# A change to a kernel

A Trainium2 kernel in raw Bass. Each change is traced through the code before it is run; then its result is given, and at the end why.

## The inputs

From the reference program:

~~~python
kernel_name = 'mk_sandwich_d1_jaxref_r4_e4b3e1'
~~~

The reference program's inputs, by name, type and shape:

~~~text
L0_attn_x: float32 [8, 512, 256]
L0_attn_W_qkv: float32 [768, 256]
L0_attn_W_o: float32 [256, 256]
L0_attn_W_LTM: float32 [16, 16, 16]
L0_attn_V_gs: float32 [16]
L0_attn_V_T0: float32 [16]
L0_attn_beta_tau: float32 [16]
L0_attn_beta_gm: float32 [16]
L0_attn_C_ch: float32 [16]
L0_attn_gamma: float32 [16]
L0_attn_alpha_ppd: float32 [1]
L0_attn_IC_threshold: float32 [1]
L0_ffn_W_fc: float32 [1024, 256]
L0_ffn_W_proj: float32 [256, 1024]
~~~

## The kernel

This version passes the check below. Parts that the changes do not touch are left out, as marked.

~~~python
from contextlib import ExitStack
import numpy as np
import concourse.bass as bass
from concourse import mybir
F32 = mybir.dt.float32
F32R = mybir.dt.float32r
ALU = mybir.AluOpType
ACT = mybir.ActivationFunctionType
AX = mybir.AxisListType
B, L, D, H, DK, F = 8, 512, 256, 16, 16, 1024
P = 128
KT = D // P
HALVES = KT
HH = H // HALVES
TILES = L // P
FT = F // P
# ... lines 17 to 24 stand in the diff
    mem, spikes = np.float32(0), 0
    for _ in range(STEPS):
        reset = np.float32(mem - np.float32(THRESHOLD) > 0)
        mem = np.float32(np.float32(BETA) * mem + y) - reset * np.float32(THRESHOLD)
        spikes += int(mem - np.float32(THRESHOLD) > 0)
    return spikes
def spike_drives():
    out = []
    for k in range(1, STEPS + 1):
        low, high = np.float32(0), np.float32(2)
        while np.nextafter(low, high, dtype=np.float32) < high:
            mid = np.float32((low + high) / 2)
            low, high = (mid, high) if spike_count(mid) < k else (low, mid)
        out.append(float(low))
    return out
DRIVES = spike_drives()
def step_features(s):
    j = s % HS
    first = j // 2 + 8 * (j % 2)
    return s // HS, (first, first + 4)
def build(nc, x, w_qkv, w_o, w_fc, w_proj, w_ltm, head_params, shared_params, ident, head_mask, pick, out):
    ctx = ExitStack()
    with ctx:
        def sb(name, shape, dt=F32):
            return ctx.enter_context(nc.sbuf_tensor(name, shape, dt))
        def ps(name, shape):
            return ctx.enter_context(nc.psum_tensor(name, shape, F32))
        def sem(name):
# ... lines 53 to 60 stand in the diff
        mean_sb = sb("mean_sb", [P, HH])
        wt = sb("wt", [P, HALVES * DK])
        hp = sb("hp", [P, 6, HALVES])
        shp = sb("shp", [P, 2])
        vn = sb("vn", [P, HALVES * DK])
        absv, zt, goc, marg, signm, sp_v, t0, t1, t2 = (
            sb(name, [P, HALVES * DK]) for name in "absv zt goc marg signm sp_v t0 t1 t2".split())
        gvt = sb("gvt", [P, HALVES])
        rch = sb("rch", [P, HALVES])
        ret = sb("ret", [P, HALVES * DK])
        coef = sb("coef", [P, HALVES * DK])
        wblk = sb("wblk", [P, HALVES, DK, HH])
        summer = sb("summer", [P, HALVES, 4, GRP, 4 * HH])
        eps_sb = sb("eps_sb", [P, 2])
        ksum = sb("ksum", [P, KT, H])
        stats = [sb(f"stats{i}", [P, TILES, 6]) for i in range(4)]
        moments = [sb(f"moments{i}", [P, 3, TILES]) for i in range(4)]
        dev = [sb(f"dev{i}", [P, TILES]) for i in range(4)]
# ... lines 79 to 84 stand in the diff
        kdev = sb("kdev", [P, TILES * HH])
        krd = sb("krd", [P, TILES * HH])
        krx = sb("krx", [P, TILES * HH, DK])
        kf = sb("kf", [P, HALVES, L])
        qf = sb("qf", [P, HALVES, L])
        vf = sb("vf", [P, L])
        vh = sb("vh", [P, HALVES, L], F32R)
        vl = sb("vl", [P, HALVES, L], F32R)
        hebb = sb("hebb", [P, 2, 2, L])
        state = sb("state", [P, NS, 2, L])
        prod = sb("prod", [P, NZ, 2, L])
        yt = sb("yt", [P, HALVES, L])
# ... lines 97 to 127 stand in the diff
        def run(eng, iteration):
            iteration(0, True, False, False, True)
            iteration(1, True, True, False, True)
# ... lines 131 to 135 left out
        def tokens(u):
            return slice(u * P, (u + 1) * P)
        def by_tile(a, b):
            return a[bass.ds(b * L, L), :].rearrange("(u p) d -> p u d", p=P)
        PASSES = ((0, 0), (0, 1), (1, 0))
        block = ctx.enter_context(nc.Block())
        @block.sync
        def _(sp):
            sp.dma_start(xa[:, :, :], by_tile(x, 0)).then_inc(S["x_in"], 16)
            sp.dma_start(ident_sb[:, :], ident).then_inc(S["tables_in"], 16)
            sp.dma_start(wqkv_raw, w_qkv.rearrange("(t p) n -> p t n", p=P)).then_inc(S["tables_in"], 16)
            sp.dma_start(mask_sb[:, :], head_mask).then_inc(S["tables_in"], 16)
            sp.dma_start(wt[:, :], w_ltm).then_inc(S["params_in"], 16)
            sp.dma_start(hp[:, :, :], head_params).then_inc(S["params_in"], 16)
# ... lines 150 to 156 stand in the diff
                    sp.dma_start(xa[:, :, :], by_tile(x, g + 1)).then_inc(S["x_in"], 16)
                if two_before:
                    sp.wait_ge(S["res_done"], at(g - 1))
                    sp.dma_start(by_tile(out, g - 2), x1k[:, :, :]).then_inc(S["out_done"], 16)
                if before:
                    if not two_before: sp.wait_ge(S["x1_done"], at(g))
                    sp.wait_ge(S["out_done"], at(16 * (g - 1)))
                    sp.dma_start(x1k[:, :, :], x1[:, :, :]).then_inc(S["keep_done"], 16)
                if now:
                    if not two_before: sp.wait_ge(S["n3_done"], at(TILES * g))
                    sp.wait_ge(S["keep_done"], at(16 * g))
                    sp.dma_start(x1[:, :, :], by_tile(x, g)).then_inc(S["again_in"], 16)
            run(sp, iteration)
            sp.wait_ge(S["out_done"], at(16 * B))
        @block.tensor
# ... lines 172 to 178 stand in the diff
                last.then_inc(S["xt_turned"], 1)
            def project(b, first_col, done):
                for t in range(KT):
                    for i, j in PASSES:
                        last = pe.matmul(p_a[:, :], wqkv_s[:, i, t, first_col:first_col + P], xt[:, j, t, :],
                                         start=(t == i == j == 0), stop=(t == KT - 1 and i == 1))
                last.then_inc(S[done], 1)
            def project_k(b, half):
                pe.wait_ge(S["xt_low"], at(KT * (b + 1)))
                pe.wait_ge(S["k_done"], at(2 * b + half))
                project(b, D + half * P, "k_proj")
            def project_v(b, half):
                pe.wait_ge(S["k_dev"], at(2 * b + half + 1))
                project(b, 2 * D + half * P, "v_proj")
            def project_q(b, half):
                pe.wait_ge(S["v_done"], at(2 * b + half + 1))
                project(b, half * P, "q_proj")
            def key_variance(b, half):
                pe.wait_ge(S["k_sq"], at(2 * b + half + 1))
                for u in range(TILES):
                    last = pe.matmul(p_a[:, u * HH:(u + 1) * HH], ksq[:, u * P:(u + 1) * P], mean_sb[:, :],
                                     start=True, stop=True)
                last.then_inc(S["k_var"], 1)
            def key_scale(b, half):
                pe.wait_ge(S["k_spread"], at(2 * b + half + 1))
                pe.wait_ge(S["q_done"], at(2 * b + half + 1))
                for u in range(TILES):
                    scale = krx[:, u * HH:(u + 1) * HH, :].rearrange("p h e -> p (h e)")
                    last = pe.transpose(p_a[:, tokens(u)], scale, ident_sb[:, :])
                last.then_inc(S["k_scale"], 1)
            def replicate(b, s):
                half, features = step_features(s)
                pe.wait_ge(S["hebb_done"], at(SLOTS * b + s - 1))
                if s % HS == 0:
                    pe.wait_ge(S["v_low"], at(2 * b + half + 1))
                for i, d in enumerate(features):
                    pe.matmul(p_rep[s % 2][:, i, :], pick_sb[:, d, :], vh[:, half, :], start=True, stop=False)
                    last = pe.matmul(p_rep[s % 2][:, i, :], pick_sb[:, d, :], vl[:, half, :], start=False, stop=True)
                last.then_inc(S["rep_done"], 1)
# ... lines 218 to 271 stand in the diff
            turn_x(0, 0)
            turn_x(0, 1)
            pe.wait_ge(S["qkv_low"], 1)
            project_k(0, 0)
            key_variance(0, 0)
            project_v(0, 0)
            project_q(0, 0)
            key_scale(0, 0)
            pe.wait_ge(S["weights_in"], 48)
# ... lines 281 to 322 stand in the diff
            act.wait_ge(S["setup_ready"], 1)
            nc.scalar.activation(zt[:, :], absv[:, :], ACT.Exp, scale=-1.0).then_inc(S["setup_exp"], 1)
            act.wait_ge(S["setup_ready"], 2)
            nc.scalar.activation(ret[:, :], goc[:, :], ACT.Exp, scale=-1.0)
            nc.scalar.activation(signm[:, :], marg[:, :], ACT.Tanh).then_inc(S["setup_exp"], 1)
            def deviation(n, b):
                act.wait_ge(S[f"n{n}_var"], at(b + 1))
                eps = eps_sb[:, 1:2] if n == 4 else eps_sb[:, 0:1]
                nc.scalar.activation(dev[n - 1][:, :], moments[n - 1][:, 2, :], ACT.Sqrt, bias=eps,
                                     scale=1.0 / D).then_inc(S[f"n{n}_dev"], 1)
            def norm(n, b, src, dst, used, count):
                act.wait_ge(S[f"n{n}_step"], at(2 * (b + 1)))
                act.wait_ge(S[used], at(count))
                for u in range(TILES):
                    nc.scalar.activation(dst[:, u, :], src[:, u, :], ACT.Identity, scale=rdev[n - 1][:, u:u + 1],
                                         bias=nmr[n - 1][:, u:u + 1]).then_inc(S[f"n{n}_done"], 1)
            def copy(src, dst, ready, count, done):
                act.wait_ge(S[ready], at(count))
# ... lines 341 to 349 stand in the diff
                nc.scalar.copy(kc[:, :], p_a[:, :])
                nc.scalar.activation(ksq[:, :], p_a[:, :], ACT.Square).then_inc(S["k_sq"], 1)
            def key_deviation(b, half):
                act.wait_ge(S["k_var"], at(2 * b + half + 1))
                nc.scalar.activation(kdev[:, :], p_a[:, 0:TILES * HH], ACT.Sqrt, bias=eps_sb[:, 0:1]).then_inc(
                    S["k_dev"], 1)
            def copy_v(b, half):
                act.wait_ge(S["v_low"], at(2 * b + half))
                copy(p_a[:, :], vf[:, :], "v_proj", 2 * b + half + 1, "v_done")
                copy(vf[:, :], vh[:, half, :], "v_done", 2 * b + half + 1, "v_high")
            def copy_q(b, half):
                act.wait_ge(S["prod_done"], at(SLOTS * (b - 1) + HS * (half + 1)))
# ... lines 362 to 431 stand in the diff
            v = nc.vector
            steps = [0]
            def step(ins):
# ... lines 435 to 437 left out
            def statistics(n, b, src, ready, count):
                dve.wait_ge(S[ready], at(count))
                dve.wait_ge(S[f"n{n}_var"], at(b))
                for u in range(TILES):
                    last = v.bn_stats(stats[n - 1][:, u, :], src[:, u, :])
                last.then_inc(S[f"n{n}_stats"], 1)
# ... lines 444 to 447 left out
                v.tensor_tensor(mo[:, 1, :], st[:, :, 1], st[:, :, 4], ALU.subtract).then_inc(S[f"n{n}_diff"], 1)
                v.tensor_tensor(mo[:, 2, :], st[:, :, 2], st[:, :, 5], ALU.add).then_inc(S[f"n{n}_diff"], 1)
                dve.wait_ge(S[f"n{n}_diff"], at(3 * b + 1))
                v.scalar_tensor_tensor(mo[:, 1, :], mo[:, 1, :], D / 4, mo[:, 1, :], ALU.mult, ALU.mult).then_inc(
# ... lines 452 to 454 left out
            def scales(n, b):
                dve.wait_ge(S[f"n{n}_dev"], at(b + 1))
                dve.wait_ge(S[f"n{n}_done"], at(TILES * b))
                v.reciprocal(rdev[n - 1][:, :], dev[n - 1][:, :]).then_inc(S[f"n{n}_step"], 1)
                dve.wait_ge(S[f"n{n}_step"], at(2 * b + 1))
                v.scalar_tensor_tensor(nmr[n - 1][:, :], moments[n - 1][:, 0, :], -0.5, rdev[n - 1][:, :], ALU.mult,
                                       ALU.mult).then_inc(S[f"n{n}_step"], 1)
            def key_reciprocal(b, half):
                dve.wait_ge(S["k_dev"], at(2 * b + half + 1))
                v.reciprocal(krd[:, :], kdev[:, :]).then_inc(S["k_rdev"], 1)
                dve.wait_ge(S["k_rdev"], at(2 * b + half + 1))
                v.tensor_copy(krx[:, :, :], krd[:, :].unsqueeze(2).broadcast_to([P, TILES * HH, DK])).then_inc(
                    S["k_spread"], 1)
            def norm_k(b, half):
# ... lines 469 to 483 stand in the diff
                if s % HS == 0:
                    dve.wait_ge(S["k_done"], at(2 * b + s // HS + 1))
                key = kf[:, s // HS, :].unsqueeze(1).broadcast_to([P, 2, L])
                v.tensor_tensor(hebb[:, s % 2, :, :], p_rep[s % 2][:, :, :], key, ALU.mult).then_inc(
                    S["hebb_done"], 1)
            def states(b, s):
                half, features = step_features(s)
                dve.wait_ge(S["hebb_done"], at(SLOTS * b + s + 1))
                dve.wait_ge(S["prod_done"], at(SLOTS * b + s + 1 - NS))
                for i, d in enumerate(features):
# ... lines 494 to 508 stand in the diff
            step(v.memset(summer[:, :, :, :, :], 0.0))
            statistics(1, 0, xa, "x_in", 16)
            dve.wait_ge(S["params_in"], 48)
            step(v.tensor_tensor(gvt[:, :], hp[:, 0, :], hp[:, 1, :], ALU.subtract))
            for half in range(HALVES):
                hs = slice(half * DK, (half + 1) * DK)
                last = v.tensor_scalar(vn[:, hs], wt[:, hs], gvt[:, half:half + 1], None, ALU.add)
            step(last)
# ... lines 517 to 530 left out
            for half in range(HALVES):
# ... lines 532 to 534 left out
                last = v.tensor_scalar(marg[:, hs], t0[:, hs], shp[:, 1:2], shp[:, 0:1], ALU.subtract, ALU.mult)
            last.then_inc(S["setup_ready"], 1)
            scales(1, 0)
            dve.wait_ge(S["tables_in"], 48)
            kw = wqkv_raw[:, :, D:2 * D].rearrange("p t (h e) -> p t h e", e=DK)
            v.tensor_scalar(mean_sb[:, :], mask_sb[:, :], 1.0 / DK, None, ALU.mult)
            for t in range(KT):
                last = v.tensor_reduce(ksum[:, t, :], kw[:, t, :, :], AX.X, ALU.add)
            step(last)
            step(v.tensor_scalar(ksum[:, :, :], ksum[:, :, :], 1.0 / DK, None, ALU.mult))
            for t in range(KT):
                v.tensor_tensor(kw[:, t, :, :], kw[:, t, :, :], ksum[:, t, :].unsqueeze(2).broadcast_to([P, H, DK]),
                                ALU.subtract).then_inc(S["centred"], 1)
            dve.wait_ge(S["qkv_high"], 1)
            v.tensor_tensor(wqkv_s[:, 1, :, :], wqkv_raw, wqkv_s[:, 0, :, :].bitcast(F32), ALU.subtract).then_inc(
                S["qkv_low"], 1)
# ... lines 551 to 554 left out
            for half in range(HALVES):
                hs = slice(half * DK, (half + 1) * DK)
                step(v.scalar_tensor_tensor(t0[:, hs], sp_v[:, hs], hp[:, 3, half:half + 1], t1[:, hs], ALU.mult,
                                            ALU.mult))
            dve.wait_ge(S["setup_exp"], 2)
            for half in range(HALVES):
# ... lines 561 to 569 stand in the diff
                hs = slice(half * DK, (half + 1) * DK)
                v.tensor_tensor(wblk[:, half, :, :], mask.broadcast_to([P, DK, HH]),
                                wt[:, hs].unsqueeze(2).broadcast_to([P, DK, HH]), ALU.mult)
                for dl in range(4):
                    by_group = coef[:, hs].rearrange("p (g l) -> p g l", g=GRP)[:, :, dl]
                    last = v.tensor_tensor(summer[:, half, dl, :, dl * HH:(dl + 1) * HH],
                                           mask.broadcast_to([P, GRP, HH]),
                                           by_group.unsqueeze(2).broadcast_to([P, GRP, HH]), ALU.mult)
            last.then_inc(S["tables_done"], 1)
            dve.wait_ge(S["tables_done"], 1)
# ... lines 580 to 608 stand in the diff
            p = nc.gpsimd
            def read(b, s):
                pool.wait_ge(S["state_done"], at(2 * (SLOTS * b + s + 1)))
                pool.wait_ge(S["sum_done"], at(HS * b + s // 2 - 1))
                if s % HS == 0:
                    pool.wait_ge(S["q_done"], at(2 * b + s // HS + 1))
                p.tensor_tensor(prod[:, s % NZ, :, :], state[:, s % NS, :, :],
                                qf[:, s // HS, :].unsqueeze(1).broadcast_to([P, 2, L]), ALU.mult).then_inc(
                    S["prod_done"], 1)
            def add_attention(b):
                pool.wait_ge(S["n2_done"], at(TILES * (b + 1)))
                pool.wait_ge(S["again_in"], at(16 * (b + 1)))
                p.tensor_tensor(x1[:, :, :], x1[:, :, :], oo[:, :, :], ALU.add).then_inc(S["x1_done"], 1)
            def add_feed_forward(b):
# ... lines 623 to 647 stand in the diff
    head_of = np.arange(P) // DK
    head_mask = (head_of[:, None] == np.arange(HH)[None, :]).astype(np.float32)
    pick = np.zeros((P, DK, P), np.float32)
    for d in range(DK):
        pick[d * HH + head_of, d, np.arange(P)] = 1.0
    return ident, head_mask, pick
def kernel(**inputs):
# ... lines 655 to 658 left out
    def by_value_feature(w):
        return w.reshape(HALVES, HH, DK, -1).transpose(0, 2, 1, 3).reshape(D, -1)
    w_qkv = a["L0_attn_W_qkv"]
    w_qkv = np.concatenate([w_qkv[:2 * D], by_value_feature(w_qkv[2 * D:])]).T
    w_o = by_value_feature(a["L0_attn_W_o"].T)
    w_ltm = a["L0_attn_W_LTM"].reshape(HALVES, HH, DK, DK).transpose(1, 3, 0, 2).reshape(P, HALVES * DK)
    names = ["V_gs", "V_T0", "beta_tau", "beta_gm", "C_ch", "gamma"]
    by_head = np.stack([a["L0_attn_" + n].reshape(HALVES, HH).T for n in names], 1)
    head_params = np.repeat(by_head, DK, 0)
    shared = np.broadcast_to(np.concatenate([a["L0_attn_alpha_ppd"], a["L0_attn_IC_threshold"]])[None], (P, 2))
    ident, head_mask, pick = constants()
# ... lines 670 to 676 left out
    for name, value in given.items():
        value = np.ascontiguousarray(value)
# ... lines 679 to 685 left out
~~~

## The check

Each version is built for the chip and then run in the instruction-level simulator with its race detector on. The run must end, and the outputs must be finite and agree with the reference within bounds. A version can fail by a data race, a semaphore race, a deadlock, NaN or inf, wrong values, a read of memory that it has not written, or a refusal by the build. The simulator fills memory that was never written with NaN and refuses most reads of bytes that still belong to an earlier tile. The race detector takes semaphore waits and drains, with what follows from them, as order. Queue order serves between TensorE's matmuls and transposes, except in the row-tile case below; on another engine it does not order a compute instruction's write after an earlier compute instruction's read, whatever the distance. It also counts as data races, when nothing orders them, two engines on one PSUM bank and 32-partition quadrant, reads included; two matmuls from different row tiles of one tiling mode into one bank and quadrant; and two Pool instructions in which different Q7 cores both read or both write the same 16 partitions, the cores being counted from each operand's start partition. A wait on an engine's compute instruction covers its earlier compute instructions. Most reads of SBUF or PSUM bytes last written under another tensor's name are refused, padding included.

## Change 1, to the kernel above

~~~diff
--- before.py
+++ after.py
@@ -17,8 +17,8 @@
 GRP = 4
 SLOTS = 16
 HS = SLOTS // HALVES
-NS = 2
-NZ = 4
+NS = 4
+NZ = 8
 LN_EPS = 1e-5
 STEPS, BETA, THRESHOLD = 5, 0.9, 1.0
 def spike_count(y):
@@ -53,8 +53,8 @@
             return ctx.enter_context(nc.semaphore(name))
         wqkv_s = sb("wqkv_s", [P, 2, KT, 3 * D], F32R)
         wfc_s = sb("wfc_s", [P, 2, KT, F], F32R)
-        wproj_s = sb("wproj_s", [P, 2, FT, D], F32R)
         wo_sb = sb("wo_sb", [P, HALVES, D])
+        wproj_sb = sb("wproj_sb", [P, FT, D])
         pick_sb = sb("pick_sb", [P, DK, P], F32R)
         ident_sb = sb("ident_sb", [P, P])
         mask_sb = sb("mask_sb", [P, HH])
@@ -79,6 +79,7 @@
         rdev = [sb(f"rdev{i}", [P, TILES]) for i in range(4)]
         nmr = [sb(f"nmr{i}", [P, TILES]) for i in range(4)]
         xa = sb("xa", [P, TILES, D])
+        xf = sb("xf", [P, KT, L])
         xt = sb("xt", [P, 2, KT, L], F32R)
         kc = sb("kc", [P, L])
         ksq = sb("ksq", [P, L])
@@ -97,31 +98,30 @@
         oo = sb("oo", [P, TILES, D])
         x1 = sb("x1", [P, TILES, D])
         x1k = sb("x1k", [P, TILES, D])
+        x1f = sb("x1f", [P, KT, L])
         x1t = sb("x1t", [P, 2, KT, L], F32R)
         hr = sb("hr", [P, 2, L])
-        hf = sb("hf", [P, 2, L])
-        ht = sb("ht", [P, 2, FT, L], F32R)
+        ht = sb("ht", [P, FT, L])
         yf = sb("yf", [P, TILES, D])
         spk = sb("spk", [P, TILES, D])
         raw = prod[:, :, :, :].rearrange("p z i l -> p (z i l)")
         wfc_raw = raw[:, 0:KT * F].rearrange("p (t n) -> p t n", t=KT)
-        wproj_raw = raw[:, KT * F:KT * F + FT * D].rearrange("p (f n) -> p f n", f=FT)
         wqkv_raw = hebb[:, :, :, :].rearrange("p z i l -> p (z i l)")[:, 0:KT * 3 * D].rearrange(
             "p (t n) -> p t n", t=KT)
         p_rep = [ps(f"p_rep{i}", [P, 2, L]) for i in range(2)]
-        p_y = [ps(f"p_y{i}", [P, L]) for i in range(HALVES)]
+        p_y = ps("p_y", [P, L])
         p_a = ps("p_a", [P, L])
-        p_c = ps("p_c", [P, L])
+        p_c = [ps(f"p_c{i}", [P, L]) for i in range(2)]
         S = {name: sem(name) for name in """
             x_in params_in tables_in weights_in again_in out_done keep_done
             setup_ready setup_exp centred qkv_high qkv_low wide_high wide_low tables_done setup_step
-            n1_stats n1_diff n1_var n1_dev n1_step n1_done  xt_turned xt_high xt_low
+            n1_stats n1_diff n1_var n1_dev n1_step n1_done  xt_turned xt_done xt_high xt_low
             k_proj k_sq k_var k_dev k_rdev k_spread k_scale k_done  v_proj v_done  q_proj q_done
             pick_in v_high v_low
             rep_done hebb_done state_done prod_done sum_done y_done
             o_proj o_done n2_stats n2_diff n2_var n2_dev n2_step n2_done x1_done
-            n3_stats n3_diff n3_var n3_dev n3_step n3_done  x1_turned x1t_high x1t_low
-            up_done relu_done h_done h_high h_low down_done yf_done
+            n3_stats n3_diff n3_var n3_dev n3_step n3_done  x1_turned x1t_done x1t_high x1t_low
+            up_done relu_done h_done down_done yf_done
             spike_step n4_stats n4_diff n4_var n4_dev n4_step n4_done res_done""".split()}
         def at(value):
             return max(value, 0) if isinstance(value, int) else value
@@ -150,7 +150,7 @@
             sp.dma_start(shp[:, :], shared_params).then_inc(S["params_in"], 16)
             sp.dma_start(wo_sb[:, :, :], w_o.rearrange("(t p) n -> p t n", p=P)).then_inc(S["weights_in"], 16)
             sp.dma_start(wfc_raw, w_fc.rearrange("(t p) n -> p t n", p=P)).then_inc(S["weights_in"], 16)
-            sp.dma_start(wproj_raw, w_proj.rearrange("(t p) n -> p t n", p=P)).then_inc(S["weights_in"], 16)
+            sp.dma_start(wproj_sb[:, :, :], w_proj.rearrange("(t p) n -> p t n", p=P)).then_inc(S["weights_in"], 16)
             def iteration(g, now, before, two_before, after):
                 if after:
                     sp.wait_ge(S["xt_turned"], at(KT * (g + 1)))
@@ -172,7 +172,7 @@
         def _(pe):
             def turn_x(b, t):
                 pe.wait_ge(S["k_done"], at(2 * b))
-                pe.wait_ge(S["xt_low"], at(KT * b + t))
+                pe.wait_ge(S["xt_done"], at(KT * b + t))
                 pe.wait_ge(S["n1_done"], at(TILES * (b + 1)))
                 for u in range(TILES):
                     last = pe.transpose(p_a[:, tokens(u)], xa[:, u, t * P:(t + 1) * P], ident_sb[:, :])
@@ -218,54 +218,52 @@
             def sums(b, m):
                 half, dl = m // 4, m % 4
                 if dl == 0:
-                    pe.wait_ge(S["y_done"], at(2 * (b - 1) + half + 1))
+                    pe.wait_ge(S["y_done"], at(2 * b + half))
                     pe.wait_ge(S["q_done"], at(2 * b + half + 1))
-                    pe.matmul(p_y[half][:, :], wblk[:, half, :, :].rearrange("p d h -> p (d h)"), qf[:, half, :],
+                    pe.matmul(p_y[:, :], wblk[:, half, :, :].rearrange("p d h -> p (d h)"), qf[:, half, :],
                               start=True, stop=False, skip_group_check=True)
                 pe.wait_ge(S["prod_done"], at(SLOTS * b + 2 * m + 2))
                 for grp in range(GRP):
                     s = 2 * m + grp // 2
-                    last = pe.matmul(p_y[half][32 * grp:32 * grp + 32, :], summer[:, half, dl, grp, :],
+                    last = pe.matmul(p_y[32 * grp:32 * grp + 32, :], summer[:, half, dl, grp, :],
                                      prod[:, s % NZ, grp % 2, :], start=False, stop=(dl == 3),
                                      skip_group_check=True)
                 last.then_inc(S["sum_done"], 1)
             def project_out(b, t):
                 pe.wait_ge(S["relu_done"], at(FT * b))
-                pe.wait_ge(S["yf_done"], at(TILES * (b - 1) + 2))
-                pe.wait_ge(S["o_done"], at(2 * b + t))
+                pe.wait_ge(S["yf_done"], at(TILES * b))
                 pe.wait_ge(S["y_done"], at(2 * (b + 1)))
                 for i in range(2):
                     for half in range(HALVES):
-                        last = pe.matmul(p_c[:, i * D:(i + 1) * D], yt[:, half, tokens(2 * t + i)], wo_sb[:, half, :],
-                                         start=(half == 0), stop=(half == HALVES - 1))
+                        last = pe.matmul(p_c[(t + 1) % 2][:, i * D:(i + 1) * D], yt[:, half, tokens(2 * t + i)],
+                                         wo_sb[:, half, :], start=(half == 0), stop=(half == HALVES - 1))
                 last.then_inc(S["o_proj"], 1)
             def turn_x1(b, t):
+                pe.wait_ge(S["n3_done"], at(TILES * (b + 1)))
                 pe.wait_ge(S["o_done"], at(2 * (b + 1)))
-                pe.wait_ge(S["yf_done"], at(TILES * b))
-                pe.wait_ge(S["x1t_low"], at(KT * b + t))
-                pe.wait_ge(S["n3_done"], at(TILES * (b + 1)))
+                pe.wait_ge(S["yf_done"], at(TILES * (b - 1) + 2 + t))
                 for u in range(TILES):
-                    last = pe.transpose(p_c[:, tokens(u)], oo[:, u, t * P:(t + 1) * P], ident_sb[:, :])
+                    last = pe.transpose(p_c[t][:, tokens(u)], oo[:, u, t * P:(t + 1) * P], ident_sb[:, :])
                 last.then_inc(S["x1_turned"], 1)
             def up(b, f):
                 pe.wait_ge(S["x1t_low"], at(KT * (b + 1)))
-                pe.wait_ge(S["relu_done"], at(FT * b + f))
+                pe.wait_ge(S["relu_done"], at(FT * b + f - 1))
+                if f == 1: pe.wait_ge(S["yf_done"], at(TILES * b))
                 for t in range(KT):
                     for i, j in PASSES:
-                        last = pe.matmul(p_c[:, :], wfc_s[:, i, t, f * P:(f + 1) * P], x1t[:, j, t, :],
+                        last = pe.matmul(p_c[(f + 1) % 2][:, :], wfc_s[:, i, t, f * P:(f + 1) * P], x1t[:, j, t, :],
                                          start=(t == i == j == 0), stop=(t == KT - 1 and i == 1))
                 last.then_inc(S["up_done"], 1)
             def down(b, u, part, next_too):
+                bank = p_c[(u + 1) % 2]
                 if part == 0:
-                    pe.wait_ge(S["h_low"], at(FT * (b + 1)))
-                    pe.wait_ge(S["relu_done"], at(FT * (b + 1)))
-                    pe.wait_ge(S["yf_done"], at(TILES * b + u))
-                    if next_too and u >= 2:
-                        pe.wait_ge(S["o_done"], at(2 * (b + 2)))
+                    pe.wait_ge(S["h_done"], at(FT * (b + 1)))
+                    pe.wait_ge(S["yf_done"], at(TILES * b + u - 1))
+                    if next_too and u < 2: pe.wait_ge(S["o_done"], at(2 * (b + 1) + u + 1))
+                    if next_too and u == 3: pe.wait_ge(S["x1t_done"], at(KT * (b + 1) + 1))
                 for f in range(part * FT // 2, (part + 1) * FT // 2):
-                    for i, j in PASSES:
-                        last = pe.matmul(p_c[:, 0:D], ht[:, i, f, tokens(u)], wproj_s[:, j, f, :],
-                                         start=(f == i == j == 0), stop=(f == FT - 1 and i == 1))
+                    last = pe.matmul(bank[:, 0:D], ht[:, f, tokens(u)], wproj_sb[:, f, :],
+                                     start=(f == 0), stop=(f == FT - 1))
                 if part == 1:
                     last.then_inc(S["down_done"], 1)
             pe.wait_ge(S["tables_in"], 48)
@@ -281,42 +279,44 @@
             pe.wait_ge(S["pick_in"], 16)
             replicate(0, 0)
             pe.wait_ge(S["tables_done"], 1)
-            pe.wait_ge(S["wide_low"], 2)
+            pe.wait_ge(S["wide_low"], 1)
             def iteration(g, now, before, two_before, after):
+                b, b1, b2 = g + 1, g - 1, g - 2
                 for s in range(SLOTS):
                     if now and s < SLOTS - 1: replicate(g, s + 1)
+                    if before and s in (0, 2): sums(b1, 6 + s // 2)
+                    if now and s >= 4 and s % 2 == 0: sums(g, (s - 4) // 2)
                     if now:
-                        if s == 0: project_k(g, 1)
-                        if s == 1: key_variance(g, 1)
-                        if s == 2: project_v(g, 1)
-                        if s == 3: project_q(g, 1)
-                        if s == 4: key_scale(g, 1)
+                        if s == 1: project_k(g, 1)
+                        if s == 2: key_variance(g, 1)
+                        if s == 3: project_v(g, 1)
+                        if s == 5: project_q(g, 1)
+                        if s == 6: key_scale(g, 1)
+                    if after:
+                        if s == 6: turn_x(b, 0)
+                        if s == 7: turn_x(b, 1)
+                        if s == 9: project_k(b, 0)
+                        if s == 10: key_variance(b, 0)
+                        if s == 11: project_v(b, 0)
+                        if s == 13: project_q(b, 0)
+                        if s == 14: key_scale(b, 0)
                     if two_before:
-                        if s < 3: up(g - 2, 5 + s)
-                        if s == 3:
-                            down(g - 2, 0, 0, before)
-                            down(g - 2, 0, 1, before)
-                        if 4 <= s < 6: down(g - 2, 1, s - 4, before)
-                    if before and s == 5:
-                        project_out(g - 1, 0)
-                        project_out(g - 1, 1)
-                    if two_before and 6 <= s < 10: down(g - 2, s // 2 - 1, s % 2, before)
-                    if after:
-                        if s == 6:
-                            turn_x(g + 1, 0)
-                            turn_x(g + 1, 1)
-                        if s == 7: project_k(g + 1, 0)
-                        if s == 8: key_variance(g + 1, 0)
-                        if s == 9: project_v(g + 1, 0)
-                        if s == 10: project_q(g + 1, 0)
-                        if s == 12: key_scale(g + 1, 0)
+                        if s == 0:
+                            up(b2, 3)
+                            up(b2, 4)
+                        if 1 <= s < 4: up(b2, 4 + s)
+                        if 5 <= s < 11: down(b2, (s - 5) // 2, (s - 5) % 2, before)
+                    if before and s == 4:
+                        project_out(b1, 0)
+                        project_out(b1, 1)
                     if before and s == 11:
-                        turn_x1(g - 1, 0)
-                        turn_x1(g - 1, 1)
-                    if before and s >= 11: up(g - 1, s - 11)
-                    if before and s in (0, 2): sums(g - 1, 6 + s // 2)
-                    if now and s >= 4 and s % 2 == 0: sums(g, (s - 4) // 2)
-                    if after and s == SLOTS - 1: replicate(g + 1, 0)
+                        turn_x1(b1, 0)
+                        turn_x1(b1, 1)
+                    if two_before and s == 12:
+                        down(b2, 3, 0, before)
+                        down(b2, 3, 1, before)
+                    if before and s >= 13: up(b1, s - 13)
+                    if after and s == SLOTS - 1: replicate(b, 0)
             run(pe, iteration)
         @block.scalar
         def _(act):
@@ -341,9 +341,10 @@
                 nc.scalar.copy(dst, src).then_inc(S[done], 1)
             def norm1(b):
                 norm(1, b, xa, xa, "x_in", 16 * (b + 1))
-            def copy_xt(b):
-                for t in range(KT):
-                    copy(p_a[:, :], xt[:, 0, t, :], "xt_turned", KT * b + t + 1, "xt_high")
+            def copy_xt(b, t):
+                act.wait_ge(S["xt_low"], at(KT * (b - 1) + t + 1))
+                copy(p_a[:, :], xf[:, t, :], "xt_turned", KT * b + t + 1, "xt_done")
+                copy(xf[:, t, :], xt[:, 0, t, :], "xt_done", KT * b + t + 1, "xt_high")
             def square_k(b, half):
                 act.wait_ge(S["k_proj"], at(2 * b + half + 1))
                 act.wait_ge(S["k_done"], at(2 * b + half))
@@ -362,70 +363,73 @@
                 copy(p_a[:, :], qf[:, half, :], "q_proj", 2 * b + half + 1, "q_done")
             def copy_y(b, half):
                 act.wait_ge(S["o_proj"], at(2 * b))
-                copy(p_y[half][:, :], yt[:, half, :], "sum_done", HS * b + 4 * (half + 1), "y_done")
+                copy(p_y[:, :], yt[:, half, :], "sum_done", HS * b + 4 * (half + 1), "y_done")
             def copy_o(b, t):
                 act.wait_ge(S["x1_turned"], at(KT * b))
-                copy(p_c[:, :], oo[:, 2 * t:2 * t + 2, :].rearrange("p u d -> p (u d)"), "o_proj", 2 * b + t + 1,
+                copy(p_c[(t + 1) % 2][:, :], oo[:, 2 * t:2 * t + 2, :].rearrange("p u d -> p (u d)"), "o_proj", 2 * b + t + 1,
                      "o_done")
-            def copy_x1t(b):
-                for t in range(KT):
-                    copy(p_c[:, :], x1t[:, 0, t, :], "x1_turned", KT * b + t + 1, "x1t_high")
+            def copy_x1t(b, t):
+                act.wait_ge(S["x1t_low"], at(KT * (b - 1) + t + 1))
+                copy(p_c[t][:, :], x1f[:, t, :], "x1_turned", KT * b + t + 1, "x1t_done")
+                copy(x1f[:, t, :], x1t[:, 0, t, :], "x1t_done", KT * b + t + 1, "x1t_high")
             def hidden(b, f):
                 act.wait_ge(S["up_done"], at(FT * b + f + 1))
                 act.wait_ge(S["h_done"], at(FT * b + f - 1))
-                act.wait_ge(S["h_low"], at(FT * b + f - 1))
-                nc.scalar.activation(hr[:, f % 2, :], p_c[:, :], ACT.Relu).then_inc(S["relu_done"], 1)
+                nc.scalar.activation(hr[:, f % 2, :], p_c[(f + 1) % 2][:, :], ACT.Relu).then_inc(S["relu_done"], 1)
                 act.wait_ge(S["relu_done"], at(FT * b + f + 1))
-                nc.scalar.activation(hf[:, f % 2, :], hr[:, f % 2, :], ACT.Square).then_inc(S["h_done"], 1)
-                copy(hf[:, f % 2, :], ht[:, 0, f, :], "h_done", FT * b + f + 1, "h_high")
+                nc.scalar.activation(ht[:, f, :], hr[:, f % 2, :], ACT.Square).then_inc(S["h_done"], 1)
             def copy_yf(b, u):
-                act.wait_ge(S["spike_step"], at(STEPS * b))
-                copy(p_c[:, 0:D], yf[:, u, :], "down_done", TILES * b + u + 1, "yf_done")
+                act.wait_ge(S["spike_step"], at(2 * STEPS * (b - 1) + STEPS * (u // 2 + 1)))
+                copy(p_c[(u + 1) % 2][:, 0:D], yf[:, u, :], "down_done", TILES * b + u + 1, "yf_done")
             deviation(1, 0)
             norm1(0)
             act.wait_ge(S["centred"], KT)
             nc.scalar.copy(wqkv_s[:, 0, :, :], wqkv_raw).then_inc(S["qkv_high"], 1)
-            copy_xt(0)
+            copy_xt(0, 0)
+            copy_xt(0, 1)
             square_k(0, 0)
             key_deviation(0, 0)
             copy_v(0, 0)
             copy_q(0, 0)
             act.wait_ge(S["weights_in"], 48)
             nc.scalar.copy(wfc_s[:, 0, :, :], wfc_raw).then_inc(S["wide_high"], 1)
-            nc.scalar.copy(wproj_s[:, 0, :, :], wproj_raw).then_inc(S["wide_high"], 1)
             def iteration(g, now, before, two_before, after):
                 b, b1, b2 = g + 1, g - 1, g - 2
                 for s in range(SLOTS):
-                    if two_before and s < 3: hidden(b2, 5 + s)
+                    if before and s == 3: copy_y(b1, 1)
+                    if two_before:
+                        if s == 0: hidden(b2, 3)
+                        if s < 4: hidden(b2, 4 + s)
                     if now:
-                        if s == 0: square_k(g, 1)
-                        if s == 1: key_deviation(g, 1)
-                        if s == 2: copy_v(g, 1)
-                        if s == 3: copy_q(g, 1)
-                    if after and s == 3: deviation(1, b)
-                    if two_before and s == 3: copy_yf(b2, 0)
-                    if before and s == 3: copy_y(b1, 1)
-                    if two_before and s == 5: copy_yf(b2, 1)
-                    if before and s == 5:
+                        if s == 1: square_k(g, 1)
+                        if s == 2: key_deviation(g, 1)
+                        if s == 3: copy_v(g, 1)
+                    if after and s == 1: deviation(1, b)
+                    if after and s == 3: norm1(b)
+                    if before and s == 4:
                         copy_o(b1, 0)
                         copy_o(b1, 1)
-                    if after and s == 5: norm1(b)
-                    if after and s == 6: copy_xt(b)
+                    if now and s == 5: copy_q(g, 1)
                     if before and s == 6: deviation(2, b1)
-                    if after and s == 7: square_k(b, 0)
+                    if two_before and s in (6, 8, 10): copy_yf(b2, s // 2 - 3)
+                    if after and s == 6: copy_xt(b, 0)
                     if before and s == 7: norm(2, b1, oo, oo, "x1_done", b1)
-                    if two_before and s == 7: copy_yf(b2, 2)
-                    if after and s == 8: key_deviation(b, 0)
-                    if after and s == 9: copy_v(b, 0)
-                    if two_before and s == 9: copy_yf(b2, 3)
+                    if after and s == 7: copy_xt(b, 1)
                     if before and s == 9: deviation(3, b1)
+                    if after and s == 9: square_k(b, 0)
                     if before and s == 10: norm(3, b1, x1, oo, "x1_done", b1 + 1)
-                    if after and s == 10: copy_q(b, 0)
-                    if before and s == 11: copy_x1t(b1)
-                    if before and s >= 11: hidden(b1, s - 11)
+                    if after and s == 10: key_deviation(b, 0)
+                    if before and s == 11:
+                        copy_x1t(b1, 0)
+                        copy_x1t(b1, 1)
                     if now and s == 11: copy_y(g, 0)
-                    if two_before and s == 12: deviation(4, b2)
-                    if two_before and s == 13: norm(4, b2, spk, spk, "res_done", b2)
+                    if after and s == 11: copy_v(b, 0)
+                    if two_before and s == 12: copy_yf(b2, 3)
+                    if after and s == 13: copy_q(b, 0)
+                    if before and s >= 13: hidden(b1, s - 13)
+                    if two_before and s == 15:
+                        deviation(4, b2)
+                        norm(4, b2, spk, spk, "res_done", b2)
             run(act, iteration)
         @block.vector
         def _(dve):
@@ -469,15 +473,6 @@
                 dve.wait_ge(S["k_scale"], at(2 * b + half + 1))
                 dve.wait_ge(S["hebb_done"], at(SLOTS * (b - 1) + HS * (half + 1)))
                 v.tensor_tensor(kf[:, half, :], p_a[:, :], kc[:, :], ALU.mult).then_inc(S["k_done"], 1)
-            def low_x(b, source, into, high, low):
-                for t in range(KT):
-                    dve.wait_ge(S[high], at(KT * b + t + 1))
-                    v.tensor_tensor(into[:, 1, t, :], source[:, :], into[:, 0, t, :].bitcast(F32),
-                                    ALU.subtract).then_inc(S[low], 1)
-            def low_v(b, half):
-                dve.wait_ge(S["v_high"], at(2 * b + half + 1))
-                v.tensor_tensor(vl[:, half, :], vf[:, :], vh[:, half, :].bitcast(F32), ALU.subtract).then_inc(
-                    S["v_low"], 1)
             def hebbian(b, s):
                 dve.wait_ge(S["rep_done"], at(SLOTS * b + s + 1))
                 dve.wait_ge(S["state_done"], at(2 * (SLOTS * b + s - 1)))
@@ -494,15 +489,16 @@
                     r = half * DK + d
                     v.tensor_tensor_scan(state[:, s % NS, i, :], ret[:, r:r + 1].broadcast_to([P, L]),
                                          hebb[:, s % 2, i, :], 0.0, ALU.mult, ALU.add).then_inc(S["state_done"], 1)
-            def spikes(b, j):
+            def spikes(b, pair, j):
+                two = slice(2 * pair, 2 * pair + 2)
                 if j == 0:
-                    dve.wait_ge(S["yf_done"], at(TILES * (b + 1)))
+                    dve.wait_ge(S["yf_done"], at(TILES * b + 2 * (pair + 1)))
                     dve.wait_ge(S["res_done"], at(b))
-                    v.tensor_scalar(spk[:, :, :], yf[:, :, :], DRIVES[0], None, ALU.is_gt).then_inc(
+                    v.tensor_scalar(spk[:, two, :], yf[:, two, :], DRIVES[0], None, ALU.is_gt).then_inc(
                         S["spike_step"], 1)
                 else:
-                    dve.wait_ge(S["spike_step"], at(STEPS * b + j))
-                    v.scalar_tensor_tensor(spk[:, :, :], yf[:, :, :], DRIVES[j], spk[:, :, :], ALU.is_gt,
+                    dve.wait_ge(S["spike_step"], at(2 * STEPS * b + STEPS * pair + j))
+                    v.scalar_tensor_tensor(spk[:, two, :], yf[:, two, :], DRIVES[j], spk[:, two, :], ALU.is_gt,
                                            ALU.add).then_inc(S["spike_step"], 1)
             v.memset(eps_sb[:, 0:1], LN_EPS)
             v.memset(eps_sb[:, 1:2], LN_EPS * STEPS ** 2)
@@ -561,9 +557,7 @@
                 hs = slice(half * DK, (half + 1) * DK)
                 step(v.scalar_tensor_tensor(coef[:, hs], signm[:, hs], hp[:, 5, half:half + 1], t0[:, hs], ALU.mult,
                                             ALU.mult))
-            low_x(0, p_a, xt, "xt_high", "xt_low")
             key_reciprocal(0, 0)
-            low_v(0, 0)
             norm_k(0, 0)
             mask = mask_sb[:, :].unsqueeze(1)
             for half in range(HALVES):
@@ -580,29 +574,25 @@
             def iteration(g, now, before, two_before, after):
                 b, b1, b2 = g + 1, g - 1, g - 2
                 for s in range(SLOTS):
-                    ends = (g, s - 1) if s > 0 else (g - 1, SLOTS - 1)
-                    ending = now if s > 0 else before
+                    ends = (g, s - 1) if s > 0 else (b1, SLOTS - 1)
                     if now: hebbian(g, s)
-                    if ending: states(*ends)
-                    if now and s == 2: key_reciprocal(g, 1)
-                    if after and s == 2: statistics(1, b, xa, "x_in", 16 * (b + 1))
-                    if now and s == 3: low_v(g, 1)
-                    if after and s == 4: scales(1, b)
-                    if now and s == 5: norm_k(g, 1)
-                    if before and s == 6: statistics(2, b1, oo, "o_done", 2 * (b1 + 1))
-                    if after and s == 6: low_x(b, p_a, xt, "xt_high", "xt_low")
-                    if before and s == 7: scales(2, b1)
-                    if after and s == 9: key_reciprocal(b, 0)
-                    if before and s == 9: statistics(3, b1, x1, "x1_done", b1 + 1)
-                    if after and s == 10: low_v(b, 0)
-                    if before and s == 10: scales(3, b1)
-                    if before and s == 11: low_x(b1, p_c, x1t, "x1t_high", "x1t_low")
-                    if two_before and s in (10, 11, 12):
-                        for j in {10: (0,), 11: (1, 2), 12: (3, 4)}[s]:
-                            spikes(b2, j)
-                    if two_before and s == 12: statistics(4, b2, spk, "spike_step", STEPS * (b2 + 1))
-                    if two_before and s == 13: scales(4, b2)
-                    if after and s == 13: norm_k(b, 0)
+                    if now if s > 0 else before: states(*ends)
+                    if after and s == 0: statistics(1, b, xa, "x_in", 16 * (b + 1))
+                    if after and s == 2: scales(1, b)
+                    if now and s == 3: key_reciprocal(g, 1)
+                    if before and s == 5: statistics(2, b1, oo, "o_done", 2 * (b1 + 1))
+                    if before and s == 6: scales(2, b1)
+                    if now and s == 7: norm_k(g, 1)
+                    if before and s == 8: statistics(3, b1, x1, "x1_done", b1 + 1)
+                    if before and s == 9: scales(3, b1)
+                    if after and s == 11: key_reciprocal(b, 0)
+                    if two_before and s in (10, 13):
+                        for j in (0, 1, 2): spikes(b2, s // 12, j)
+                    if two_before and s in (11, 14):
+                        for j in (3, 4): spikes(b2, s // 12, j)
+                    if two_before and s == 14: statistics(4, b2, spk, "spike_step", 2 * STEPS * (b2 + 1))
+                    if after and s == 15: norm_k(b, 0)
+                    if two_before and s == 15: scales(4, b2)
             run(dve, iteration)
         @block.gpsimd
         def _(pool):
@@ -623,25 +613,34 @@
                 pool.wait_ge(S["n4_done"], at(TILES * (b + 1)))
                 pool.wait_ge(S["keep_done"], at(16 * (b + 1)))
                 p.tensor_tensor(x1k[:, :, :], x1k[:, :, :], spk[:, :, :], ALU.add).then_inc(S["res_done"], 1)
-            def low_h(b, f):
-                pool.wait_ge(S["h_high"], at(FT * b + f + 1))
-                p.tensor_tensor(ht[:, 1, f, :], hf[:, f % 2, :], ht[:, 0, f, :].bitcast(F32), ALU.subtract).then_inc(
-                    S["h_low"], 1)
+            def rest(value, high, low, ready, count, done):
+                pool.wait_ge(S[ready], at(count))
+                p.tensor_tensor(low, value, high.bitcast(F32), ALU.subtract).then_inc(S[done], 1)
+            def low_x(b, t):
+                rest(xf[:, t, :], xt[:, 0, t, :], xt[:, 1, t, :], "xt_high", KT * b + t + 1, "xt_low")
+            def low_x1(b, t):
+                rest(x1f[:, t, :], x1t[:, 0, t, :], x1t[:, 1, t, :], "x1t_high", KT * b + t + 1, "x1t_low")
+            def low_v(b, half):
+                rest(vf[:, :], vh[:, half, :], vl[:, half, :], "v_high", 2 * b + half + 1, "v_low")
+            p.dma_start(pick_sb[:, :, :], pick).then_inc(S["pick_in"], 16)
+            low_x(0, 0)
+            low_x(0, 1)
+            low_v(0, 0)
+            rest(wfc_raw, wfc_s[:, 0, :, :], wfc_s[:, 1, :, :], "wide_high", 1, "wide_low")
+            pool.wait_ge(S["wide_low"], 1)
             def iteration(g, now, before, two_before, after):
+                b, b1, b2 = g + 1, g - 1, g - 2
                 for s in range(SLOTS):
                     if s > 0 and now: read(g, s - 1)
-                    if s == 0 and before: read(g - 1, SLOTS - 1)
-                    if two_before and s < 3: low_h(g - 2, 5 + s)
-                    if before and s == 8: add_attention(g - 1)
-                    if before and s >= 11: low_h(g - 1, s - 11)
-                    if two_before and s == 14: add_feed_forward(g - 2)
-            p.dma_start(pick_sb[:, :, :], pick).then_inc(S["pick_in"], 16)
-            for n, (raw_w, split) in enumerate(((wfc_raw, wfc_s), (wproj_raw, wproj_s))):
-                pool.wait_ge(S["wide_high"], n + 1)
-                p.tensor_tensor(split[:, 1, :, :], raw_w, split[:, 0, :, :].bitcast(F32), ALU.subtract).then_inc(
-                    S["wide_low"], 1)
-            pool.wait_ge(S["wide_low"], 2)
-            pool.wait_ge(S["qkv_low"], 1)
+                    if s == 0 and before: read(b1, SLOTS - 1)
+                    if now and s == 4: low_v(g, 1)
+                    if before and s == 7: add_attention(b1)
+                    if after and s in (7, 8): low_x(b, s - 7)
+                    if before and s == 12:
+                        low_x1(b1, 0)
+                        low_x1(b1, 1)
+                    if after and s == 12: low_v(b, 0)
+                    if two_before and s == 15: add_feed_forward(b2)
             run(pool, iteration)
 def constants():
     ident = np.eye(P, dtype=np.float32)
~~~

### Trace

1. Diff in order:
- NS 2→4, NZ 4→8: `state` 16384 B, `prod` 32768 B per partition.
- `wproj_s` (F32R pair) becomes fp32 `wproj_sb`; `xf` and `x1f` are new; `hf` is gone; `ht` becomes one fp32 copy.
- `wproj_raw` is gone. `p_y` becomes one bank, `p_c` two.
- Semaphores: `xt_done`, `x1t_done` new; `h_high`, `h_low` gone.
- SP: W_proj is loaded straight into `wproj_sb`.
- PE: waits altered in `turn_x`, `sums`, `project_out`, `turn_x1`, `up`, `down`; startup waits `wide_low` 1; new per-step schedule.
- ACT: `copy_xt`/`copy_x1t` per t through `xf`/`x1f`; `hidden`, `copy_yf`, schedule.
- DVE: `low_x`, `low_v` leave; `spikes` runs per pair; schedule.
- Pool: `low_h` leaves; `rest`, `low_x`, `low_x1`, `low_v` arrive; the `qkv_low` wait is removed.

2. Does SBUF still fit? Bytes per partition, small tensors rounded up to 32. `wqkv_s` 12288, `wfc_s` 16384, `wo_sb` 2048, `wproj_sb` 8192, `pick_sb` 8192: 47104. Ident through nmr, including `wblk` 1024 and `summer` 4096: 8704, giving 55808. `xa` 4096, `xf` 4096, `xt` 8192: 72192. `kc`, `ksq`, `kdev`, `krd`, `krx`: 6400, giving 78592. `kf`, `qf`, `vf`, `vh`, `vl`: 18432, giving 97024. `hebb` 8192, `state` 16384, `prod` 32768, `yt` 4096: 158464. `oo`, `x1`, `x1k`, `x1f`: 16384, giving 174848. `x1t` 8192, `hr` 4096, `ht` 16384, `yf` and `spk` 8192: 211712. The Trainium skill's SBUF page leaves about 208 KiB, so about 1,200 B remain.

3. PSUM: `p_rep` takes 4 banks, `p_y` 1, `p_a` 1, `p_c` 2, which makes 8 of 8.

4. Startup. PE `turn_x(0,1)` waits `xt_done` 1, which ACT's `copy_xt(0,0)` gives. Pool's `low_x(0,0)` and `low_x(0,1)` wait `xt_high` 1 and 2, so `project_k(0,0)` gets `xt_low` 2. `low_v(0,0)` waits `v_high` 1 and raises `v_low` to 1 for `replicate(0,0)`. Pool then needs `wide_high` 1, which ACT raises after `weights_in` 48. PE has its own `weights_in` 48 wait, so `wproj_sb` is written before use. Pool never touches `hebb`, hence losing `qkv_low` uncovers nothing. No cycle appears here.

5. Does the raw W_fc in `prod` survive long enough? It is 2048 floats, slots 0 and 1. Pool waits `wide_low` 1 before `read(0,0)`, and `wide_high` covers ACT's read.

6. Rings. `states` waits `prod_done` ≥ 16b+s-3; slot s%4 was last read by product s-4, which that count includes. `read` waits `sum_done` ≥ 8b+s//2-1; reusing slot s%8 needs only s//2-3. Both are sufficient.

7. Single `p_y`: `sums` at m=0 waits `y_done` 2b and at m=4 waits 2b+1. ACT's `copy_y(g,0)` at s=11 follows m=3 (PE s=10) and precedes m=4 (PE s=12). `copy_y(b1,1)` at s=3 follows m=7 (PE s=2) and precedes `sums(g,0)` at s=4. The bank is handed over in order.

8. `xf`: `copy_xt(b,t)` waits `xt_low` ≥ 2(b-1)+t+1, so Pool has finished with the old value. The old `xt` readers on PE precede `turn_x`, whose `xt_turned` ACT awaits. `low_v` similarly follows `v_high`, while `copy_v` waits for the previous `v_low`.

9. Iteration 0 (now, after) reaches `turn_x(1,0)` at s=6 with `k_done` 2; `norm_k(0,1)` on DVE at s=7 needs only `key_scale(0,1)`, earlier on PE, and `hebbian(0,7)`, fed by `replicate(0,7)` also earlier on PE. No blockage.

10. Iteration 1 (before, not two_before): `project_out(0,·)` at s=4 waits `relu_done` 0, `yf_done` 4*0=0, `y_done` 2. It passes. It writes `p_c[1]` then `p_c[0]`; `copy_o` reads the same indices. `turn_x1(0,t)` waits `o_done` 2 and `yf_done` ≥ -2+t, clamped to 0. `up(0,0)`, `up(0,1)`, `up(0,2)` run at s=13, 14, 15; the f=1 extra wait is `yf_done` 0. No `down` is issued here, since `down` belongs to `two_before`. So `yf_done` leaves iteration 1 at 0.

11. Iteration 2: b1=1, b2=0. PE s=0..3 issues `up(0,3)` to `up(0,7)`. At s=4 PE reaches `project_out(b1, 0)`. Does its wait have a producer by then? The line is `pe.wait_ge(S["yf_done"], at(TILES * b))` with b=1, so it needs 4. `yf_done` is raised only by `copy_yf(b2, ...)`: for batch 0 by ACT at s=6, 8, 10, 12 of this iteration. Each waits `down_done` 1 to 4.

12. `down_done` comes from PE's `down(b2, (s - 5) // 2, (s - 5) % 2, before)` at 5 ≤ s < 11 and `down(b2, 3, ...)` at s=12, all behind the blocked `project_out` in PE's stream. PE waits for `yf_done` 4, ACT for `down_done` 1, and `down` sits behind PE's wait. The old wait was `TILES * (b - 1) + 2`, which is 2 for b=1, with tiles 0 and 1 issued before `project_out`; the new schedule issues none.

13. Could another increment supply it? No other printed line increments `yf_done`, and TensorE's reordering concerns only weight loads, not a `wait_ge` in the sequencer. The call lines of `run` after iteration 1 are left out, but eight batches with outputs need iteration 2 to run batch 1's `project_out`, and every printed `down` is under `two_before`, with g-2.

14. Remaining `yf_done` waits agree with the schedule: `turn_x1(b1,1)` at s=11 needs 4*b2+3, after three `down`s; `up(b1,1)` at s=14 needs 4*b1, after `down(b2,3)` at s=12. `hidden(b1,0)` rewrites `ht` only after `up_done`, behind `down(b2,3)` on PE. `spikes` with s//12 gives pairs 0, 0, 1, 1 and counts 5 and 10. Only `project_out` asks for copies that come after it.

15. Forecast: the space total is tight but closes, and iterations 0 and 1 show no unordered access. The circular wait at iteration 2, s=4 is met on every schedule, so the run should stop there with PE waiting for `yf_done` 4.

Verdict before the run: it deadlocks (chance of passing: 3 in 100).

### Result

The version deadlocked.

~~~text
DeadlockException: Deadlock detected!
simulate(): machine quiescent with 6 timeline(s) still parked — deadlock:
  Core 0: ACT waits for PE, PE waits for ACT.
  The program has branches, so an instruction said to be still to come may never run.
  Core 0: ACT is stuck at I-1906 (TensorCopy, kernel.py:341): o_proj (Sem147) is 2 and must be >= 3. PE I-815 (Matmult, kernel.py:238) would add 1, but comes 4 instructions after I-811, where PE is stuck; 5 more instructions would add to it.
  Core 0: PE is stuck at I-811 (EventSemaphore, just before kernel.py:238): yf_done (Sem170) is 0 and must be >= 4. ACT I-1933 (TensorCopy, kernel.py:341) would add 1, but comes 9 instructions after I-1906, where ACT is stuck; 15 more instructions would add to it.
  Core 0: SP is stuck at I-3898 (FusedRegOps, just before kernel.py:160): res_done (Sem178) is 0 and must be >= 1. PL I-3799 (TensorTensor, kernel.py:615) would add 1, but comes 44 instructions after I-3690, where PL is stuck; 3 more instructions would add to it.
  Core 0: DVE is stuck at I-2898 (EventSemaphore, just before kernel.py:446): o_done (Sem148) is 2 and must be >= 4. ACT I-1906 (TensorCopy, kernel.py:341) would add 1, but ACT is stuck at it; 5 more instructions would add to it.
  Core 0: PL is stuck at I-3690 (EventSemaphore, just before kernel.py:605): state_done (Sem143) is 74 and must be >= 76. DVE I-2792 (TensorScalarPtr, kernel.py:490) adds 1 on each pass of its loop, and DVE is stuck in that loop at I-2898; 65 more instructions would add to it.
~~~

## Trying a fix

Steps 11 and 12 found this fault. PE's I-811, at yf_done 0 of 4, is the wait in project_out for batch 1; ACT's I-1906, at o_proj 2 of 3, is copy_o(1, 0). The wait must ask for batch b - 2's copies, TILES * (b - 1).

~~~diff
--- before.py
+++ after.py
@@ -232,5 +232,5 @@
             def project_out(b, t):
                 pe.wait_ge(S["relu_done"], at(FT * b))
-                pe.wait_ge(S["yf_done"], at(TILES * b))
+                pe.wait_ge(S["yf_done"], at(TILES * (b - 1)))
                 pe.wait_ge(S["y_done"], at(2 * (b + 1)))
                 for i in range(2):
~~~

For batch 1 the wait becomes 0, and later counts come from the iteration before, so PE reaches down. The last readers of both p_c banks before project_out are batch b - 1's final two Relus, which relu_done 8b covers. The waits of down, turn_x1 and up on o_done, x1t_done and yf_done match their banks. The remaining risk is a race or circular wait in the later iterations, which the deadlock hid; a recount of their order finds none. Chance of passing: 89 in 100.

The patched version stopped with an error in the simulator.

~~~text
ValueError: sem-ge-reg wait on semaphore #170 (yf_done) compares with register PE_tmp_838 = -1, which the hardware reads as unsigned 4294967295. A wait value must be between 0 and 2147483647.
~~~

### A second try, on top of the first

The first fault is gone and one it hid now shows: PE gets past project_out of batch 1 and reaches down(b2, 0, 0). Its line waits yf_done for TILES * b + u - 1; with batch 0 and u = 0 that is 4*0 + 0 - 1 = -1, the message's number. at() clamps only Python integers; here b is likely a loop register. Change 1 brought in the minus one. The patch must ask nothing at u = 0: h_done 8(b + 1) and o_done already cover p_c[1]. ACT's copy_yf has the same slip: 10 * (0 - 1) + 5 = -5 for u = 0 and 1. Waiting for 10b covers batch b - 1's spikes, all issued an iteration earlier, and is never negative. The other printed waits of the loop recount to at least 0 from iteration 2.

~~~diff
--- before.py
+++ after.py
@@ -259,5 +259,5 @@
                 if part == 0:
                     pe.wait_ge(S["h_done"], at(FT * (b + 1)))
-                    pe.wait_ge(S["yf_done"], at(TILES * b + u - 1))
+                    if u > 0: pe.wait_ge(S["yf_done"], at(TILES * b + u - 1))
                     if next_too and u < 2: pe.wait_ge(S["o_done"], at(2 * (b + 1) + u + 1))
                     if next_too and u == 3: pe.wait_ge(S["x1t_done"], at(KT * (b + 1) + 1))
@@ -380,5 +380,5 @@
                 nc.scalar.activation(ht[:, f, :], hr[:, f % 2, :], ACT.Square).then_inc(S["h_done"], 1)
             def copy_yf(b, u):
-                act.wait_ge(S["spike_step"], at(2 * STEPS * (b - 1) + STEPS * (u // 2 + 1)))
+                act.wait_ge(S["spike_step"], at(2 * STEPS * b))
                 copy(p_c[(u + 1) % 2][:, 0:D], yf[:, u, :], "down_done", TILES * b + u + 1, "yf_done")
             deviation(1, 0)
~~~

Both negative counts go. At u = 0 the last p_c[1] user is copy_o, or the Relu of up 6 when no batch follows; both are waited for. For u = 2 and 3 the spike_step value is unchanged, 10b; for u = 0 and 1 it is stricter, but DVE raises it in the iteration before, so no cycle arises. Spikes of batch b may add early, yet come after the counted ones. A hidden race in the later iterations remains the main risk. Chance of passing: 88 in 100.

The patched version passed the check.

The pass confirms that the later iterations are free of races and cycles in the simulator; it was not run on a chip. The patch cures both faults and gives up no overlap: ACT's previous `norm(4, ...)` already follows all those spikes. In the first try, "must ask for batch b - 2's copies" is false: those copies precede the Relus that `relu_done` 8b counts on ACT, so `project_out` needs no `yf_done` wait at all. "must ask nothing at u = 0" is false, since `TILES * b` would serve too. The -5 in `copy_yf` was recounted, never shown by a run, and its hunk was not tested alone.

## Why change 1 failed

A count may not ask for an increment that needs work standing behind the waiting instruction; the rule comes from the code's in-order queues. Before the change two `down` tiles stood ahead of `project_out`, which protected the old count. A chip would hang too: the Trainium skill's page on debugging hangs names unsatisfiable semaphore waits as a cause.

The second rule, from the simulator's message, is that a wait value may not be negative. `at` passes a register expression through unclamped, so each offset has to hold for the smallest batch the loop sees, batch 0 in `b2`. The old counts, `TILES * b + u` in `down` and `STEPS * b` in `copy_yf`, were never below zero.

The trace in hindsight. Steps 11 and 12 decided the deadlock. Step 12 is false in "ACT for `down_done` 1": ACT stops earlier, at s=4 in `copy_o(1, 0)`, and never reaches `copy_yf` at s=6. Step 14 matched the remaining `yf_done` waits with the schedule but did not evaluate `TILES * b + u - 1` at batch 0 and tile 0, and so missed the second fault; the first try's forecast missed it too. Step 13 rested partly on the left-out calls in `run`; SP's place in the deadlock message confirms iteration 2. The patched version ran the later iterations as well, and no further fault showed.

To carry over. When a schedule moves work between steps of a software pipeline, recompute each cross-batch wait and check that nothing its producers need in turn stands behind the waiting instruction on that instruction's own queue, starting with the first iteration where the count is above zero. Then evaluate each count at the first batch a loop register can hold, since a clamp for constants does not protect it from going negative.
